# A change to a kernel

A Trainium2 kernel in raw Bass. Each change is traced through the code before it is run; then its result is given, and at the end why.

## The inputs

From the reference program:

~~~python
kernel_name = 'mk_xattn_ffn_d2_seqx_r4_875f87'
~~~

The reference program's inputs, by name, type and shape:

~~~text
x: float32 [8, 256, 256]
ctx_1024: float32 [8, 256, 256]
mask_BxSxS2_bf0: bool [8, 256, 256]
L0_xattn_Wq: float32 [256, 256]
L0_xattn_Wk: float32 [256, 256]
L0_xattn_Wv: float32 [256, 256]
L0_xattn_Wout: float32 [256, 256]
L0_xattn_b_out: float32 [256]
L0_ffn_Wg: float32 [256, 16]
L0_ffn_bg: float32 [16]
L0_ffn_bias: float32 [16]
L0_ffn_W1: float32 [16, 256, 512]
L0_ffn_b1: float32 [16, 512]
L0_ffn_W2: float32 [16, 512, 256]
L0_ffn_b2: float32 [16, 256]
L1_xattn_Wq: float32 [256, 256]
L1_xattn_bq: float32 [256]
L1_xattn_Wk: float32 [256, 256]
L1_xattn_bk: float32 [256]
L1_xattn_Wv: float32 [256, 256]
L1_xattn_bv: float32 [256]
L1_xattn_Wo: float32 [256, 256]
L1_xattn_bo: float32 [256]
L1_ffn_ln_g: float32 [256]
L1_ffn_ln_b: float32 [256]
L1_ffn_Wr: float32 [256, 7]
L1_ffn_W1: float32 [7, 256, 1024]
L1_ffn_W3: float32 [7, 256, 1024]
L1_ffn_W2: float32 [7, 1024, 256]
L1_ffn_W1s: float32 [256, 1024]
L1_ffn_W3s: float32 [256, 1024]
L1_ffn_W2s: float32 [1024, 256]
~~~

## The kernel

This version passes the check below. Parts that the changes do not touch are left out, as marked.

~~~python
from contextlib import ExitStack, contextmanager
import numpy as np
import concourse.bass as bass
from concourse import mybir
F32 = mybir.dt.float32
F32R = mybir.dt.float32r
BF16 = mybir.dt.bfloat16
I32 = mybir.dt.int32
U32 = mybir.dt.uint32
U8 = mybir.dt.uint8
ALU = mybir.AluOpType
ACT = mybir.ActivationFunctionType
AX = mybir.AxisListType
P = 128
B, S, D = 8, 256, 256
# ... lines 16 to 18 left out
DC = D // P
H = 16
DK = D // H
HPC = P // DK
LN_EPS = 1e-5
PARTS = 3
STACK_Q = (0, 0, 0, 1, 1, 2)
STACK_K = (0, 1, 2, 0, 1, 0)
KS = len(STACK_Q) * DK
G = 4
KT = KS + 2 * G
# ... lines 30 to 68 left out
    m["before"] = sb("before", [P, P], BF16)
# ... lines 70 to 77 left out
    m["block_expert"] = sb("block_expert", [P, NB0], I32)
    return m
LAST_ROWS = slice((B - 1) * TPB, NT)
def primed(eng, *signals):
    for s in signals:
        eng.sem_inc(s, 1)
def done(n):
    return n + 2
def before(n):
    return n + 1
def store_parts(eng, parts_dram, w, n, parts, stored):
    dst = parts_dram[w, bass.ds(n, 1)].rearrange("n a c p s -> p (n a c) s")
    eng.dma_start(dst, parts.rearrange("p a c s -> p (a c) s")).then_inc(stored, 16)
def load_stack(eng, stack, j, parts_dram, w, n, loaded, only=range(PARTS)):
    for r, part in enumerate((STACK_Q, STACK_K)[w]):
        if part not in only:
            continue
        src = parts_dram[w, bass.ds(n, 1), part].rearrange("n c (d h) s -> d (n c) (h s)", h=HPC)
        eng.dma_start(stack[r * DK:(r + 1) * DK, j].rearrange("d (c h) s -> d c (h s)", h=HPC), src).then_inc(loaded, 16)
def lead(eng, signal, n):
    eng.sem_inc(signal, n)
def free(u):
    return u + 1
def ready(u, n=0):
    return u + 1 + n
def attend_block(nc, m, a, layer, W, parts_dram, vals, fill, ctxT, x=None, masks=None, ye=None, constants=False, ahead=None, router=None):
    causal = masks is not None
    KINDS = (1, 0)
    biased = "bq" in W
    ctx = ExitStack()
    with ctx:
        def sb(name, shape, dt=F32):
            return ctx.enter_context(nc.sbuf_tensor(f"{name}_{layer}", shape, dt))
        signal = ctx.enter_context(signals(nc, m["resting"]))
        def sem(name):
            return signal(f"{name}_{layer}")
        pool_stepped, pool_splits = sem("pool_stepped"), [0]
        measured = sem("measured")
        def sems(name, n=2):
            return [sem(f"{name}{j}") for j in range(n)]
        RING = 2
        if ahead is None:
            wk, wv, wq, wo = (sb(n, [P, DC, D]) for n in ("wk", "wv", "wq", "wo"))
            bo = sb("bo", [P, D])
            cst = sb("cst", [P, 2, DC, S])
        else:
            wk, wv, wq, wo, bo, bias, bvb, cst = (ahead[n] for n in ("wk", "wv", "wq", "wo", "bo", "bias", "bvb", "cst"))
        qs, ks = sb("qs", [KT, 2, H, S], BF16), sb("ks", [KT, 2, H, S], BF16)
        stacks = (qs, ks)
        top_parts = sb("top_parts", [P, 2, TPB, 2, G], BF16)
        probs = sb("probs", [P, 2, G, TPB * S])
        v = sb("v", [P, 2, TPB, H, ROWS])
        o = sb("o", [P, 2, S])
        share = sb("share", [P, 2, TPB, G])
        on = sb("on", [P, 2, TPB, H, DK])
        oT = sb("oT", [P, DC, S])
        stats = sb("stats", [P, TPB, 6])
        mv = sb("mv", [P, TPB, 2])
        row_stats = sb("row_stats", [P, NT + 2 * TPB, 6])
        mean_var = sb("mean_var", [P, NT + 2 * TPB, 2])
        spread = sb("spread", [P, NT])
        bits = sb("bits", [P, NT])
        near = sb("near", [P, NT])
        rstd = sb("rstd", [P, NT])
        offset = sb("offset", [P, NT])
        warm = sb("warm", [P, 1])
        h = sb("h", [P, 2, TPB, D])
        hT = sb("hT", [P, 2, DC, S])
        full = sb("full", [P, 2, len(KINDS), DC, S])
        rest = sb("rest", [P, len(KINDS), DC, S])
        parts = sb("cut", [P, 2, len(KINDS), PARTS, DC, S], BF16)
        if ye is not None:
            back = sb("back", [P, B, TPB, 2, D])
        if fill:
            zeros = sb("zeros", [P, 2048])
        if causal:
            shut = sb("shut", [P, 2, B, TPB, S], BF16)
            flags = sb("flags", [P, 2, B * TPB * S], U8)
            later = sb("later", [P, 2, TPB, S], BF16)
        ps = ctx.enter_context(nc.psum_tensor(f"att_ps_{layer}", [P, 8, 512], F32))
# ... lines 158 to 164 stand in the diff
        spread_ready, root_ready = sem("spread_ready"), sem("root_ready")
        var_ready, root_made = sem("var_ready"), sem("root_made")
        ident_ready, minus_ready, identb_ready = sem("ident_ready"), sem("minus_ready"), sem("identb_ready")
        h_ready, h_turned, hT_ready = sem("h_ready"), sem("h_turned"), sem("hT_ready")
        made = [sem("q_made"), sem("k_made")]
        taken = [sem("q_taken"), sem("k_taken")]
        v_made, v_taken = sem("v_made"), sem("v_taken")
        parts_ready = [sem("q_parts_ready"), sem("k_parts_ready")]
        parts_stored, stacks_loaded = sems("parts_stored"), sems("stacks_loaded")
        v_ready = sem("v_ready")
        scored, reduced = sem("scored"), sem("reduced")
        top_ready, top_turned, row_ready = sem("top_ready"), sem("top_turned"), sem("row_ready")
        scoredT, exped, valued, o_ready = sem("scoredT"), sem("exped"), sem("valued"), sem("o_ready")
        o_turned, normed = sem("o_turned"), sem("normed")
        all_turned, all_taken = sem("all_turned"), sem("all_taken")
        out_made, out_taken = sem("out_made"), sem("out_taken")
        block = ctx.enter_context(nc.Block())
        AHEAD = 2 * H
        FEED, NORM = 2, 3
        MAGIC = 0x5F3759DF
        SLOTS = {0: ("k", 0), 1: ("k", 1), 3: ("rows", 0), 5: ("all", 0), 7: ("q", 0), 8: ("q", 1),
                 10: ("out", 0), 11: ("out", 1), 13: ("v", 0), 14: ("v", 1)}
        TAKEN = {2: "k", 4: "rows", 6: "all", 9: "q", 15: "v"}
        H_SLOTS = (0, 1)
        UNITS = [(0, 0, 4), (1, 0, 2), (1, 2, 2)] if causal else [(t, x, 2) for t in range(TPB) for x in (0, 2)]
        NU = len(UNITS)
        WIDE = S + P if causal else 2 * S
        def keys(qt):
            return (qt + 1) * P if causal else S
        def first_q(kt):
            return kt * P if causal else 0
        def after(at):
            n, j, r, g = at
            return (n, j, r, g + 1) if g + 1 < NG else (n + 1, 1 - j, r + j, 0)
        def prior(at):
            n, j, r, g = at
            return (n, j, r, g - 1) if g else (n - 1, 1 - j, None, NG - 1)
        def group(at):
            return at[0] * NG + at[3]
        def unit_bank(at, u):
            return SB + (at[3] * NU + u) % RING
        def fed(n):
            return not isinstance(n, int) or n + FEED < B
        def normed_ahead(n):
            return not isinstance(n, int) or n + NORM < B
        def batches(eng, batch):
            batch(0, 0, 0, True, False)
            with eng.Fori(0, (B - NORM - 1) // 2) as i:
                batch(2 * i + 1, 1, i, False, False)
                batch(2 * i + 2, 0, i + 1, False, False)
            for n in range(B - NORM, B):
                batch(n, n % 2, n // 2, False, n == B - 1)
        def by_query(at):
            return ps[:, OB + at[3] % 2, S:2 * S].rearrange("p (t x r) -> p t x r", t=TPB, x=G)
        def early(f):
            return isinstance(f, int) and f < FEED
        def place(f, bank):
            return bank + f if early(f) else XB
        def tops_at(g):
            return ps[:, MB, (g % 2) * TPB * G:(g % 2 + 1) * TPB * G].rearrange("p (t x) -> p t x", t=TPB)
        def comes(n, kind):
            if kind in ("all", "out"):
                return not (isinstance(n, int) and n == 0)
            return fed(n)
        def xres_tile(n, t):
            return m["xres"][:, bass.ds(n * TPB + t, 1), :].rearrange("p a d -> p (a d)")
        def split(eng, f, w):
            j, at = f % 2, KINDS.index(w)
            whole, r, pt = full[:, j, at], rest[:, at], parts[:, j, at]
            eng.wait_ge(taken[w], f + 1)
            if f >= 2:
                eng.wait_ge(parts_stored[j], 16 * len(KINDS) * (f // 2))
            first = eng.tensor_copy(pt[:, 0], whole)
            eng.drain()
            eng.tensor_tensor(r, whole, pt[:, 0], ALU.subtract)
            eng.drain()
            second = eng.tensor_copy(pt[:, 1], r)
            eng.drain()
            third = eng.tensor_tensor(pt[:, 2], r, pt[:, 1], ALU.subtract)
            if f == 0 and w == 0:
                first.then_inc(piece_ready, 1)
                second.then_inc(piece_ready, 1)
            third.then_inc(parts_ready[w], 1)
        def split_stepwise(pool, f, w):
            j, at = f % 2, KINDS.index(w)
            whole, r, pt = full[:, j, at], rest[:, at], parts[:, j, at]
            step = 3 * (pool_splits[0] + 1)
            pool_splits[0] += 1
            pool.wait_ge(taken[w], f + 1)
            if f >= 2:
                pool.wait_ge(parts_stored[j], 16 * len(KINDS) * (f // 2))
            pool.tensor_copy(pt[:, 0], whole).then_inc(pool_stepped, 1)
            pool.wait_ge(pool_stepped, step - 2)
            pool.tensor_tensor(r, whole, pt[:, 0], ALU.subtract).then_inc(pool_stepped, 1)
            pool.wait_ge(pool_stepped, step - 1)
# ... lines 260 to 265 stand in the diff
            eng.wait_ge(flags_loaded[f >= FEED], 16 * 2)
            eng.tensor_scalar(shut[:, :, f], masks_of(f), MASKED, None, ALU.mult)
            eng.drain()
            eng.tensor_tensor(shut[:, :, f], shut[:, :, f], later[:], ALU.add).then_inc(shut_ready, 1)
        def rows_back(eng, f):
            for loaded in back_loaded:
                eng.wait_ge(loaded, 16 * TPB * (f + 1))
        def stats_at(f, ring, t):
            return NT + ring[0] * TPB + t if ring else f * TPB + t
        def root(eng, f, n):
            def of(ap, lo=f * TPB):
                return ap[:, lo:lo + n * TPB]
            at = stats_at(f, (f % 2,) if ye is not None and f >= NORM else None, 0)
            y, off, a = of(rstd), of(offset), of(near)
            newton(eng, y, of(mean_var[:, :, 1], at), of(spread), of(bits), a)
            eng.tensor_tensor(a, of(mean_var[:, :, 0], at), y, ALU.mult)
            eng.drain()
            return eng.tensor_scalar(off, a, -1.0, None, ALU.mult)
        def newton(eng, y, var, nh, b, a):
            eng.tensor_scalar(nh, var, LN_EPS, None, ALU.add)
            eng.drain()
            eng.tensor_copy(b, nh.bitcast(I32))
            eng.tensor_scalar(nh, nh, -0.5, None, ALU.mult)
            eng.drain()
            eng.tensor_scalar(y.bitcast(I32), b, -0.5, float(MAGIC), ALU.mult, ALU.add)
            for _ in range(3):
                eng.drain()
                eng.tensor_tensor(a, y, y, ALU.mult)
                eng.drain()
                eng.tensor_tensor(a, a, nh, ALU.mult)
                eng.drain()
                eng.tensor_scalar(a, a, 1.5, None, ALU.add)
                eng.drain()
                eng.tensor_tensor(y, y, a, ALU.mult)
            eng.drain()
        @block.sync
        def _(sp):
            def load_context(f):
                if f >= 2:
                    sp.wait_ge(v_made, f - 1)
                sp.dma_start(cst[:, f % 2], ctxT.rearrange("(c p) t -> p c t", p=P)[:, :, f * S:(f + 1) * S]).then_inc(ctx_loaded[f % 2], 16)
            def load_x(part):
                tiles = (slice(0, TPB), slice(TPB, NORM * TPB), slice(NORM * TPB, NT))[part]
                sp.dma_start(m["xres"][:, tiles], x[:, tiles]).then_inc(x_loaded[part], 16)
            def load_matrix(dst, name, loaded):
                sp.dma_start(dst[:], W[name].rearrange("(c p) n -> p c n", p=P)).then_inc(loaded, 16)
            def load_flags(part):
                some = (slice(0, FEED * TPB * S), slice(FEED * TPB * S, B * TPB * S))[part]
                for w in range(2):
                    sp.dma_start(flags[:, w, some], masks[:, w, some]).then_inc(flags_loaded[part], 16)
            if x is not None:
                load_context(0)
                load_matrix(wk, "Wk", wk_loaded)
                load_x(0)
                load_matrix(wq, "Wq", wq_loaded)
                load_matrix(wv, "Wv", wv_loaded)
                load_x(1)
                if causal:
                    load_flags(0)
                load_context(1)
                sp.dma_start(bo[:], W["bo"].partition_broadcast(P)).then_inc(bo_loaded, 16)
            else:
                for loaded in ctx_loaded:
                    lead(sp, loaded, 16)
            def store(f, i, w):
                sp.wait_ge(parts_ready[w], f + 1)
                store_parts(sp, parts_dram, w, f, parts[:, f % 2, i], parts_stored[f % 2])
            def store_and_load(f, i, w):
# ... lines 334 to 352 stand in the diff
            load_context(FEED)
            store_and_load(1, 0, 1)
            store_and_load(1, 1, 0)
# ... lines 356 to 361 stand in the diff
                    store(f, i, w)
                sp.wait_ge(scoredT, (f + 1) * H)
                if f + FEED < B:
                    load_context(f + FEED)
                sp.wait_ge(parts_stored[j], 16 * len(KINDS) * (f // 2 + 1))
                for w in KINDS:
                    load_stack(sp, stacks[w], j, parts_dram, w, f, stacks_loaded[j])
            for dst, name in zip(router["rows"], router["names"]):
                sp.dma_start(dst, a[name].partition_broadcast(P)).then_inc(router["loaded"], 16)
            sp.dma_start(router["wr"][:], a[router["matrix"]].rearrange("(c p) e -> p c e", p=P)).then_inc(router["loaded"], 16)
        @block.gpsimd
        def _(pool):
            zero_parts = [buf.rearrange("r d -> (r d)").rearrange("(p f) -> p f", p=P) for buf in fill]
            def clear_rows(n):
                for part in zero_parts:
                    cols = part.shape[1] // B
                    pool.dma_start(part[:, n * cols:(n + 1) * cols], zeros[:, 0:cols]).then_inc(zeros_stored, 16)
            def gather(f, tiles=range(TPB)):
                for t in tiles:
                    for c in range(2):
                        at = m["slot_back"][:, c, f * TPB + t:f * TPB + t + 1]
                        if f:
                            pool.wait_ge(back_loaded[c], 16 * (f * TPB + t))
                        pool.indirect_dma_start(back[:, f, t, c], None, ye, bass.IndirectOffsetOnAxis(ap=at, axis=0)).then_inc(back_loaded[c], 16)
            def values(n):
                pool.wait_ge(v_taken, n + 1)
                if n >= 2:
                    pool.wait_ge(valued, (n - 1) * NG + 2)
                for t in range(TPB):
                    to = v[:, n % 2, t, :, 0:DK]
                    if biased:
                        last = pool.tensor_tensor(to, vals[:, n * TPB + t], bvb[:].rearrange("p (h d) -> p h d", h=H), ALU.add)
                    else:
                        last = pool.tensor_copy(to, vals[:, n * TPB + t])
                last.then_inc(v_ready, 1)
            def join_bias(f):
                pool.wait_ge(h_ready, f + 1)
                xt = m["xres"][:, f * TPB:(f + 1) * TPB]
                pool.tensor_tensor(xt, xt, bo[:].unsqueeze(1).to_broadcast([P, TPB, D]), ALU.add).then_inc(bo_joined, 1)
            if ye is not None:
                for f in range(NORM):
                    gather(f)
            if constants:
                pool.memset(m["ident"][:], 0.0)
                pool.drain()
                pool.affine_select(out=m["ident"][:], in_=m["ident"][:], compare_op=ALU.not_equal, fill=1.0,
                                   base=0, pattern=[[-1, P]], channel_multiplier=1).then_inc(ident_ready, 1)
                pool.memset(m["minus"][:], 0.0)
                for part in range(2):
                    pool.drain()
                    last = pool.affine_select(out=m["minus"][:], in_=m["minus"][:], compare_op=ALU.not_equal, fill=-1.0,
                                              base=-(KS + part * G), pattern=[[-1, G], [0, S]], channel_multiplier=1)
                last.then_inc(minus_ready, 1)
                pool.tensor_copy(m["identb"][:], m["ident"][:]).then_inc(identb_ready, 1)
            if causal:
                pool.memset(later[:], 0.0)
                pool.drain()
                for t in range(TPB):
                    pool.affine_select(out=later[:, 0, t], in_=later[:, 0, t], compare_op=ALU.is_ge, fill=MASKED,
                                       base=t * P, pattern=[[-1, S]], channel_multiplier=1)
                    last = pool.affine_select(out=later[:, 1, t], in_=later[:, 1, t], compare_op=ALU.is_ge, fill=MASKED,
                                              base=-t * P, pattern=[[1, S]], channel_multiplier=-1)
                last.then_inc(later_ready, 1)
            if ye is None:
                pool.memset(v[:], 1.0)
            if constants:
                pool.memset(m["ones"][:], 1.0)
                pool.memset(m["before"][:], 1.0)
                pool.drain()
                pool.affine_select(out=m["before"][:], in_=m["before"][:], compare_op=ALU.is_gt, fill=0.0,
                                   base=0, pattern=[[1, P]], channel_multiplier=-1)
            if ye is None:
                pool.drain()
            else:
                pool.wait_ge(ahead["loaded"], ahead["count"])
                pool.wait_ge(v_cleared, 1)
            values(0)
            if ye is not None:
                gather(NORM)
            if causal:
# ... lines 442 to 481 left out
        def _(dve):
            lead(dve, reduced, RING)
            lead(dve, normed, 2)
            lead(dve, out_taken, 1)
# ... lines 486 to 508 left out
            def normalize(at):
                n, j, r, g = at
                dve.wait_ge(o_turned, ready(group(at)))
                sums, dst = by_query(at)[:, :, :, DK], share[:, g % 2]
                if causal:
                    dve.tensor_scalar(dst, sums, 1e-30, None, ALU.max)
                    dve.drain()
                    dve.reciprocal(dst, dst)
                else:
                    dve.reciprocal(dst, sums)
                dve.drain()
                dve.tensor_tensor(on[:, j, :, g * G:(g + 1) * G, :], by_query(at)[:, :, :, 0:DK],
                                  dst.unsqueeze(3).to_broadcast([P, TPB, G, DK]), ALU.mult).then_inc(normed, 1)
# ... lines 522 to 528 left out
            def aggregate(n):
# ... lines 530 to 534 left out
                if isinstance(n, int) and n == B - 2:
# ... lines 536 to 612 left out
            if ye is not None:
                dve.memset(v[:], 1.0).then_inc(v_cleared, 1)
# ... lines 615 to 647 left out
        def _(act):
            lead(act, exped, RING)
            def norm_rows(f, j, t):
                if t == 0:
                    if ye is not None:
                        act.wait_ge(root_ready, f + 1)
                    elif isinstance(f, int):
# ... lines 655 to 657 left out
                    if not (isinstance(f, int) and f < 2):
# ... lines 659 to 661 left out
                if t == TPB - 1:
                    last.then_inc(h_ready, 1)
            def take_turned(f, j):
                act.wait_ge(h_turned, f + 1)
                if not (isinstance(f, int) and f < 2):
                    act.wait_ge(made[0], f - 1)
                act.activation(hT[:, j].rearrange("p c s -> p (c s)"), ps[:, place(f, OB), :], ACT.Copy).then_inc(hT_ready, 1)
            def take_whole(f, j, w):
                bank, to = place(f, (TB, SB)[w]), full[:, j, KINDS.index(w)]
                act.wait_ge(made[w], f + 1)
                if not (isinstance(f, int) and f < 2):
                    act.wait_ge(parts_ready[w], f - 1)
                if biased:
                    for c in range(DC):
                        last = act.activation(to[:, c, :], ps[:, bank, c * S:(c + 1) * S], ACT.Identity, bias=bias[:, w, c:c + 1])
                else:
                    last = act.activation(to.rearrange("p c s -> p (c s)"), ps[:, bank, :], ACT.Copy)
                last.then_inc(taken[w], 1)
            def take_values(f):
                act.wait_ge(v_made, f + 1)
                act.activation(vals[:, bass.ds(f * TPB, TPB), :, :],
                               ps[:, place(f, OB), :].rearrange("p (t h d) -> p t h d", t=TPB, h=H), ACT.Copy).then_inc(v_taken, 1)
            def take(at):
                g = at[3]
                act.wait_ge(valued, ready(group(at), 2))
                act.wait_ge(normed, free(group(at)))
                act.activation(o[:, g % 2], ps[:, OB + g % 2, 0:S], ACT.Copy).then_inc(o_ready, 1)
            def take_all(n):
                act.wait_ge(all_turned, n + 1)
                act.activation(oT[:].rearrange("p c s -> p (c s)"), ps[:, XB, :], ACT.Copy).then_inc(all_taken, 1)
            def take_unit(n, j, slot):
                kind, f = TAKEN.get(slot), n + FEED
                if kind is None or not comes(n, kind):
                    return
                if kind == "k":
                    take_whole(f, j, 1)
                elif kind == "rows":
                    take_turned(f, j)
                elif kind == "q":
                    take_whole(f, j, 0)
                elif kind == "v":
                    take_values(f)
                elif kind == "all":
                    take_all(n - 1)
            def batch(n, j, r, first, last):
                for g in range(NG):
                    at = (n, j, r, g)
                    act.wait_ge(top_turned, ready(group(at)))
                    act.activation(qs[KS:KT, j, g * G:(g + 1) * G, :], ps[KS:KT, TB, 0:S].unsqueeze(1).to_broadcast([2 * G, G, S]),
                                   ACT.Copy).then_inc(row_ready, 1)
                    if not (first and g == 0):
                        take(prior(at))
                    act.wait_ge(valued, free(group(at)))
                    for x0 in range(G):
                        slot = g * G + x0
                        take_unit(n, j, slot)
                        act.wait_ge(scoredT, ready(n * H + slot, AHEAD))
                        act.activation(probs[:, g % 2, x0, 0:WIDE], ps[:, TB + x0 % RING, 0:WIDE], ACT.Exp, scale=DK ** -0.5).then_inc(exped, 1)
                        if slot in H_SLOTS and fed(n):
                            norm_rows(n + FEED, j, H_SLOTS.index(slot))
            def square_root(f, n, k):
                some = slice(f * TPB, (f + n) * TPB)
                act.wait_ge(var_ready, k)
                act.activation(rstd[:, some], spread[:, some], ACT.Sqrt).then_inc(root_made, 1)
            if ye is not None:
                act.wait_ge(ahead["loaded"], ahead["count"])
                act.activation(warm[:], m["ident"][:, 0:1], ACT.Sqrt)
                for f in range(FEED):
                    take_whole(f, f, 1)
                    take_values(f)
            square_root(0, 1, 1)
            for f in range(FEED):
                if ye is None and f:
                    take_whole(f, f, 1)
                for t in range(TPB):
                    norm_rows(f, f, t)
                if ye is None and f == 0:
                    take_whole(f, f, 1)
                take_turned(f, f)
                if f and ye is not None:
# ... lines 742 to 749 stand in the diff
                act.activation(warm[:], offset[:, 0:1], ACT.Exp)
            batches(act, batch)
            take((B - 1, 1, None, NG - 1))
            take_all(B - 1)
        @block.tensor
        def _(pe):
            lead(pe, valued, 2)
            lead(pe, scoredT, AHEAD)
            def turn_rows(f, j):
                pe.wait_ge(h_ready, f + 1)
                for t in range(TPB):
                    for c in range(DC):
                        last = pe.transpose(ps[:, place(f, OB), c * S + t * P:c * S + (t + 1) * P], h[:, j, t, c * P:(c + 1) * P], m["ident"][:])
                last.then_inc(h_turned, 1)
            def make_queries(f, j, dh):
                if dh == 0:
                    pe.wait_ge(hT_ready, f + 1)
                for c in range(DC):
                    last = pe.matmul(ps[:, place(f, TB), dh * S:(dh + 1) * S], wq[:, c, dh * P:(dh + 1) * P], hT[:, j, c, :],
                                     start=c == 0, stop=c == DC - 1)
                if dh == DC - 1:
                    last.then_inc(made[0], 1)
            def make_keys(f, j, r, dh):
                if dh == 0:
                    pe.wait_ge(ctx_loaded[j], 16 * (r + 1))
                for c in range(DC):
                    last = pe.matmul(ps[:, place(f, SB), dh * S:(dh + 1) * S], wk[:, c, dh * P:(dh + 1) * P], cst[:, j, c, :],
                                     start=c == 0, stop=c == DC - 1)
                if dh == DC - 1:
                    last.then_inc(made[1], 1)
            def make_values(f, j, t):
                for c in range(DC):
                    last = pe.matmul(ps[:, place(f, OB), t * D:(t + 1) * D], cst[:, j, c, t * P:(t + 1) * P], wv[:, c, :],
                                     start=c == 0, stop=c == DC - 1)
                if t == TPB - 1:
                    last.then_inc(v_made, 1)
            def score(at, u):
# ... lines 787 to 793 stand in the diff
                for x1 in range(heads):
                    hd = g * G + x0 + x1
                    out = ps[:, unit_bank(at, u), x1 * 512 // heads:x1 * 512 // heads + keys(qt)]
                    last = pe.matmul(out, qs[0:KS, j, hd, qt * P:(qt + 1) * P], ks[0:KS, j, hd, 0:keys(qt)], start=True, stop=not causal)
                    if causal:
                        last = pe.matmul(out, m["identb"][:], closed(n, 0, qt, 0, keys(qt)), start=False, stop=True)
                last.then_inc(scored, 1)
            def closed(n, w, t, lo, hi):
                return shut[:, w, bass.ds(n, 1), t, lo:hi].rearrange("p a k -> p (a k)")
            def turn_tops(at):
                n, j, r, g = at
                pe.wait_ge(top_ready, ready(group(at)))
                pe.wait_ge(exped, free(n * H + g * G))
                for t in range(TPB):
                    last = pe.matmul(ps[KS:KT, TB, t * P:(t + 1) * P], top_parts[:, g % 2, t].rearrange("p a g -> p (a g)"),
                                     m["identb"][:], start=True, stop=True, tile_position=(0, KS))
                last.then_inc(top_turned, 1)
            def scoreT(at, x0):
                n, j, r, g = at
                hd = g * G + x0
                if x0 == 0:
                    pe.wait_ge(row_ready, ready(group(at)))
                if x0 == 0 and g == 0:
                    pe.wait_ge(keys_set, 1 if ye is None and isinstance(n, int) and n == 0 else 2)
                pe.wait_ge(exped, free(n * H + hd))
                col = 0
                for kt in range(TPB):
                    q0 = first_q(kt)
                    out = ps[:, TB + x0 % RING, col:col + S - q0]
                    col += S - q0
                    last = pe.matmul(out, ks[:, j, hd, kt * P:(kt + 1) * P], qs[:, j, hd, q0:S], start=True, stop=not causal)
                    if causal:
                        last = pe.matmul(out, m["identb"][:], closed(n, 1, kt, q0, S), start=False, stop=True)
                last.then_inc(scoredT, 1)
            def value(at):
                n, j, r, g = at
                if g == 0:
                    pe.wait_ge(v_ready, n + 1)
                pe.wait_ge(normed, free(group(at)))
                pe.wait_ge(exped, ready(n * H + g * G + G - 1, RING))
                for kt in range(TPB):
                    q0 = first_q(kt)
                    for x0 in range(G):
                        last = pe.matmul(ps[x0 * ROWS:(x0 + 1) * ROWS, OB + g % 2, q0:S], v[:, j, kt, g * G + x0, :],
                                         probs[:, g % 2, x0, kt * S:kt * S + S - q0], start=kt == 0, stop=kt == TPB - 1,
                                         tile_position=(0, x0 * ROWS))
                last.then_inc(valued, 1)
            def turn_o(at):
                g = at[3]
                pe.wait_ge(o_ready, ready(group(at)))
                for t in range(TPB):
                    last = pe.transpose(ps[:, OB + g % 2, S + t * P:S + (t + 1) * P], o[:, g % 2, t * P:(t + 1) * P], m["ident"][:])
                last.then_inc(o_turned, 1)
            def turn_all(n, j):
                pe.wait_ge(normed, ready(n * NG + NG - 1, 2))
                for c in range(DC):
                    for t in range(TPB):
                        last = pe.transpose(ps[:, XB, c * S + t * P:c * S + (t + 1) * P],
                                            on[:, j, t].rearrange("p h d -> p (h d)")[:, c * P:(c + 1) * P], m["ident"][:])
                last.then_inc(all_turned, 1)
            def project(n, t):
                if t == 0:
                    pe.wait_ge(all_taken, n + 1)
                for c in range(DC):
                    last = pe.matmul(ps[:, XB, t * D:(t + 1) * D], oT[:, c, t * P:(t + 1) * P], wo[:, c, :], start=c == 0, stop=c == DC - 1)
                if t == TPB - 1:
                    last.then_inc(out_made, 1)
            def feed(n, j, r, slot):
                if slot not in SLOTS or not comes(n, SLOTS[slot][0]):
                    return
                kind, half = SLOTS[slot]
                f = n + FEED
                first = isinstance(n, int) and n == 0
                if kind == "k":
                    if half == 0:
                        pe.wait_ge(v_taken, f)
                    make_keys(f, j, r + 1, half)
                elif kind == "rows":
                    pe.wait_ge(taken[1], f + 1)
                    turn_rows(f, j)
                elif kind == "all":
# ... lines 875 to 880 left out
                elif kind == "q":
# ... lines 882 to 884 left out
                elif kind == "out":
# ... lines 886 to 888 left out
                elif kind == "v":
                    if half == 0 and first:
                        pe.wait_ge(taken[0], f + 1)
                    elif half == 0:
# ... lines 893 to 926 left out
            else:
                pe.wait_ge(ahead["loaded"], ahead["count"])
# ... lines 929 to 954 left out
            if ye is None:
                for w in KINDS:
# ... lines 957 to 970 left out
def route_block(nc, m, layer, E, a, hall, router, shared=None, biases=None, rows=None, W=None, ctxT=None, ahead=None):
    ctx = ExitStack()
    with ctx:
# ... lines 974 to 976 left out
        def sem(name):
            return signal(f"{name}_r{layer}")
        def sems(name, n=2):
            return [sem(f"{name}{j}") for j in range(n)]
        capped = layer == 1
        N2 = 2 * NT
        wr, w_loaded = router["wr"], router["loaded"]
# ... lines 984 to 1020 left out
        h_ready, turned, hT_ready = sem("h_ready"), sems("turned"), sems("hT_ready")
        rows_stored = sem("rows_stored")
        logits_made = sems("logits_made")
# ... lines 1024 to 1030 left out
        def _(sp):
            if biases:
# ... lines 1033 to 1039 left out
                loaded = ahead["loaded"]
                for name in ("Wk", "Wv", "Wq", "Wo"):
                    sp.dma_start(ahead[name.lower()][:], W[name].rearrange("(c p) n -> p c n", p=P)).then_inc(loaded, 16)
                for w, name in enumerate(("bq", "bk")):
                    sp.dma_start(ahead["bias"][:, w], W[name].rearrange("(c p) -> p c", p=P), allow_slow_non_contiguous=True).then_inc(loaded, 16)
                for name in ("bo", "bv"):
                    sp.dma_start(ahead["bo" if name == "bo" else "bvb"][:], W[name].partition_broadcast(P)).then_inc(loaded, 16)
                for j in range(2):
                    sp.dma_start(ahead["cst"][:, j], ctxT.rearrange("(c p) t -> p c t", p=P)[:, :, j * S:(j + 1) * S]).then_inc(loaded, 16)
# ... lines 1049 to 1257 left out
def experts0_block(nc, m, a, rows, ye, b1, b2, b_loaded):
    ctx = ExitStack()
    with ctx:
# ... lines 1261 to 1263 left out
        def sem(name):
            return signal(f"{name}_e0")
        def sems(name, n):
            return [sem(f"{name}{j}") for j in range(n)]
# ... lines 1268 to 1287 left out
        w_loaded, x_loaded, y_stored = sems("w_loaded", RING), sems("x_loaded", RING), sems("y_stored", RING)
# ... lines 1289 to 1319 left out
        def _(act):
            lead(act, hid_ready, 2)
# ... lines 1322 to 1352 left out
        def _(dve):
            for stored in y_stored:
                lead(dve, stored, 16)
            lead(dve, y_ready, 2)
            lead(dve, xT_ready, 2)
# ... lines 1358 to 1404 left out
        def _(pe):
            lead(pe, turned, TURNED)
            lead(pe, hid_made, MADE)
            lead(pe, y_made, Y_MADE)
# ... lines 1409 to 1451 left out
def experts1_block(nc, m, a, hall, xe, ye, out, sw, sw_loaded):
    ctx = ExitStack()
    with ctx:
# ... lines 1455 to 1457 left out
        def sem(name):
            return signal(f"{name}_e1")
        def sems(name, n=2):
            return [sem(f"{name}{j}") for j in range(n)]
# ... lines 1462 to 1477 left out
        w_loaded = sems("w_loaded")
        w_high, w_cut = sem("w_high"), sem("w_cut")
        sw_high, sw_cut = sem("sw_high"), sem("sw_cut")
        shared_stored, slots_filled = sem("shared_stored"), sems("slots_filled")
# ... lines 1482 to 1487 left out
        back_loaded, joined, out_stored = [sems(f"back_loaded{n}_") for n in range(NT // 2)], sem("joined"), sem("out_stored")
# ... lines 1489 to 1528 left out
        def _(sp):
# ... lines 1530 to 1553 left out
            dst = out.rearrange("(n p) d -> p n d", p=P)
            last = S3.tiles[0]
            for p in range(last // 2):
                sp.wait_ge(joined, p + 1)
                sp.dma_start(dst[:, 2 * p:2 * p + 2], m["xres"][:, 2 * p:2 * p + 2]).then_inc(out_stored, 16)
            sp.wait_ge(joined, last // 2 + 1)
            sp.dma_start(dst[:, last:NT], m["xres"][:, last:NT]).then_inc(out_stored, 16)
            sp.wait_ge(out_stored, 16 * (last // 2 + 1))
        @block.gpsimd
        def _(pool):
# ... lines 1564 to 1571 left out
            with pool.Fori(0, E1) as e:
# ... lines 1573 to 1578 left out
                pool.sem_inc(y_free, 1)
# ... lines 1580 to 1586 left out
        def _(act):
# ... lines 1588 to 1606 left out
            def body(lot, row, following, previous):
                v = lot.v
                for u in range(UN):
# ... lines 1610 to 1622 left out
                    elif u == UN - 2 and lot is S1:
                        weights_high(FIRST, 0)
                    elif u % 2 == 0 and not lot.tiles:
# ... lines 1626 to 1629 left out
                if lot.tiles:
                    act.sem_inc(y_taken[0], 1)
# ... lines 1632 to 1636 left out
        def _(dve):
            lead(dve, w_cut, 2)
            lead(dve, mixed, 2)
            lead(dve, x_staged, 1)
# ... lines 1641 to 1685 left out
            def body(lot, row, following, previous):
                v = lot.v
                for u in range(UN):
# ... lines 1689 to 1701 left out
                    elif u == UN - 2 and lot is S1:
                        weights_rest(FIRST, 0)
                    elif u % 2 == 0 and not lot.tiles:
# ... lines 1705 to 1710 left out
                    else:
                        if u % 2:
                            for loaded in back_loaded[u // 2]:
                                dve.wait_ge(loaded, 32)
                            routed_join((u - 1, u))
                            if u < lot.tiles[0]:
                                dve.drain()
                                dve.sem_inc(joined, 1)
                if not following:
                    finish(lot)
                    dve.drain()
                    dve.sem_inc(joined, 1)
# ... lines 1723 to 1725 left out
        def _(pe):
            lead(pe, x_turned, 1)
            lead(pe, first_done, 1)
            lead(pe, second_done, 4)
# ... lines 1730 to 1741 left out
            def first(lot, u):
# ... lines 1743 to 1746 left out
                elif half == 0 and not lot.tiles:
# ... lines 1748 to 1774 left out
            def body(lot, row, following, previous):
                for u in range(UN):
# ... lines 1777 to 1779 left out
                    elif previous:
# ... lines 1781 to 1786 left out
def two_layers(nc, a, out):
    with ExitStack() as ctx:
# ... lines 1789 to 1794 left out
        parts = [nc.dram_tensor(f"parts_{layer}", (2, B, PARTS, DC, P, S), BF16, kind="Internal").ap() for layer in range(2)]
        def router_of(layer, E, matrix, names, width):
# ... lines 1797 to 1799 left out
            return {"wr": wr, "table": table, "rows": [table[:, x, :] for x in range(2)], "matrix": matrix, "names": names,
                    "loaded": signal(f"router_loaded_{layer}")}
        routers = [router_of(0, E0, "Wg", ("bg", "bias"), E0), router_of(1, E1, "Wr", ("ln_g", "ln_b"), D)]
        with nc.sbuf_tensor("vals_0", [P, NT, H, DK], F32) as vals:
            attend_block(nc, m, a, 0, W[0], parts[0], vals, (xe1,), a["ctxT"], x=a["x"], masks=a["masks"], constants=True, router=routers[0])
        with ExitStack() as layer, signals(nc, m["resting"]) as signal:
            def sb(scope, name, shape, dt=F32):
                return scope.enter_context(nc.sbuf_tensor(f"{name}_ahead", shape, dt))
            ahead = {"loaded": signal("ahead_loaded"), "count": 16 * 10}
# ... lines 1809 to 1817 left out
            with nc.sbuf_tensor("vals_1", [P, NT, H, DK], F32) as vals:
                attend_block(nc, m, a, 1, W[1], parts[1], vals, (), a["ctxT"], ye=ye0, ahead=ahead, router=routers[1])
        with nc.sbuf_tensor("hall_1", [P, NT, D], F32) as hall:
            with nc.sbuf_tensor("sw", [P, FC1, W1C], F32) as sw, signals(nc, m["resting"]) as signal:
# ... lines 1822 to 1824 left out
def lay_out(i):
    c = np.ascontiguousarray
    masks = np.stack([i["mask_BxSxS2_bf0"], i["mask_BxSxS2_bf0"].transpose(0, 2, 1)])
    def by_channel(w):
        return w.reshape(*w.shape[:-1], DC, HPC, DK).swapaxes(-1, -2).reshape(w.shape)
# ... lines 1830 to 1859 left out
~~~

## The check

Each version is built for the chip and then run in the instruction-level simulator with its race detector on. The run must end, and the outputs must be finite and agree with the reference within bounds. A version can fail by a data race, a semaphore race, a deadlock, NaN or inf, wrong values, a read of memory that it has not written, or a refusal by the build. The simulator fills memory that was never written with NaN and refuses most reads of bytes that still belong to an earlier tile.

## Change 1, to the kernel above

~~~diff
--- before.py
+++ after.py
@@ -158,7 +158,7 @@
         SB, TB, OB, MB, XB = 0, 2, 4, 6, 7
         wo_loaded, bo_loaded, bo_joined, zeros_stored = sem("wo_loaded"), sem("bo_loaded"), sem("bo_joined"), sem("zeros_stored")
         wq_loaded, wk_loaded, wv_loaded = sem("wq_loaded"), sem("wk_loaded"), sem("wv_loaded")
-        v_cleared, piece_ready, pieces_stored = sem("v_cleared"), sem("piece_ready"), sems("pieces_stored", PARTS)
+        v_cleared, piece_ready, first_loaded = sem("v_cleared"), sem("piece_ready"), sems("first_loaded")
         x_loaded, ctx_loaded, flags_loaded = sems("x_loaded", 3), sems("ctx_loaded"), sems("flags_loaded")
         back_loaded = sems("back_loaded")
         shut_ready, later_ready, keys_set = sem("shut_ready"), sem("later_ready"), sem("keys_set")
@@ -260,6 +260,12 @@
             pool.tensor_copy(pt[:, 1], r).then_inc(pool_stepped, 1)
             pool.wait_ge(pool_stepped, step)
             pool.tensor_tensor(pt[:, 2], r, pt[:, 1], ALU.subtract).then_inc(parts_ready[w], 1)
+        def first_queries(eng, c):
+            for part in range(PARTS):
+                eng.wait_ge(piece_ready if part < PARTS - 1 else parts_ready[0], part + 1 if part < PARTS - 1 else 1)
+                for r in range(len(STACK_Q)):
+                    if STACK_Q[r] == part:
+                        eng.dma_start(qs[r * DK:(r + 1) * DK, 0, c * HPC:(c + 1) * HPC], parts[:, 0, KINDS.index(0), part, c]).then_inc(first_loaded[c], 16)
         def masks_of(f):
             return flags[:].rearrange("p w (b k) -> p w b k", b=B)[:, :, f].rearrange("p w (t k) -> p w t k", t=TPB)
         def close(eng, f):
@@ -334,19 +340,10 @@
                 store(f, i, w)
                 sp.wait_ge(parts_stored[f], 16 * (i + 1))
                 load_stack(sp, stacks[w], f, parts_dram, w, f, stacks_loaded[f])
-            def first_queries():
-                for part in range(PARTS):
-                    sp.wait_ge(piece_ready if part < PARTS - 1 else parts_ready[0], part + 1 if part < PARTS - 1 else 1)
-                    dst = parts_dram[0, 0, part].rearrange("c p s -> p c s")
-                    sp.dma_start(dst, parts[:, 0, KINDS.index(0), part]).then_inc(pieces_stored[part], 16)
-                for part in range(PARTS):
-                    sp.wait_ge(pieces_stored[part], 16)
-                    load_stack(sp, qs, 0, parts_dram, 0, 0, stacks_loaded[0], (part,))
-                sp.sem_inc(parts_stored[0], 16)
             if ye is not None:
                 rows_back(sp, 0)
             store_and_load(0, 0, 1)
-            first_queries()
+            first_queries(sp, 0)
             if ye is None:
                 load_x(2)
                 load_matrix(wo, "Wo", wo_loaded)
@@ -356,6 +353,10 @@
             load_context(1 + FEED)
             if causal:
                 load_flags(1)
+            for loaded in first_loaded:
+                sp.wait_ge(loaded, 16 * len(STACK_Q))
+            lead(sp, parts_stored[0], 16)
+            lead(sp, stacks_loaded[0], 16 * len(STACK_Q))
             for f in range(FEED, B):
                 j = f % 2
                 for i, w in enumerate(KINDS):
@@ -742,8 +743,12 @@
                     square_root(NORM - 1, 1, 3)
                     act.activation(warm[:], offset[:, 0:1], ACT.Exp)
                 take_whole(f, f, 0)
+                if f == 0 and ye is not None:
+                    first_queries(act, 1)
                 if f == 0:
                     square_root(1, 1 if ye is not None else NORM - 1, 2)
+                if f == 0 and ye is None:
+                    first_queries(act, 1)
                 if ye is None:
                     take_values(f)
             if ye is None:
@@ -787,7 +792,12 @@
                 n, j, r, g = at
                 qt, x0, heads = UNITS[u]
                 if g == 0 and u == 0:
-                    pe.wait_ge(stacks_loaded[j], 16 * len(STACK_Q) * 2 * (r + 1))
+                    if isinstance(n, int) and n == 0:
+                        pe.wait_ge(stacks_loaded[j], 16 * len(STACK_K))
+                        for loaded in first_loaded:
+                            pe.wait_ge(loaded, 16 * len(STACK_Q))
+                    else:
+                        pe.wait_ge(stacks_loaded[j], 16 * len(STACK_Q) * 2 * (r + 1))
                     if causal:
                         pe.wait_ge(shut_ready, n + 1)
                 pe.wait_ge(reduced, free(group(at) * NU + u))
~~~

### Trace

1. Hunks in order.
 - Semaphores: `pieces_stored` (3) goes, `first_loaded` (2) comes.
 - New `first_queries(eng, c)`: waits on `piece_ready` and `parts_ready[0]`, then copies by DMA from `parts[:, 0, KINDS.index(0), part, c]` to `qs[r*DK:(r+1)*DK, 0, c*HPC:(c+1)*HPC]`, incrementing `first_loaded[c]`.
 - SP: the old `first_queries` (store to DRAM, load back, `sem_inc(parts_stored[0], 16)`) goes; `first_queries(sp, 0)` is called.
 - SP, before the batch loop: waits on both `first_loaded`, then `lead(sp, parts_stored[0], 16)` and `lead(sp, stacks_loaded[0], 96)`.
 - ACT: `first_queries(act, 1)`, before `square_root(1, ...)` in layer 1 and after it in layer 0.
 - PE `score`: for n = 0 it waits `stacks_loaded[0] >= 96` and both `first_loaded >= 96`; otherwise as before.

2. Is the layout right? DK = 16, HPC = 8, KS = 96. The load path reads `"n c (d h) s -> d (n c) (h s)"`, so channel partition p = d*8 + h goes to partition r*16 + d, head c*8 + h. The new source is [128, 256] in order (d h), s; the destination is [16, 8, 256] in order d, h, s. Both hold 32768 elements in the same linear order. Source and destination each step partitions in dim 0 only, as the Trainium skill's SBUF page demands. For c = 1 the heads are 8 to 15. Values are right. The two operand shapes differ in rank; every printed older DMA with a rearrange makes them equal. The builder's view of that is not printed, so it remains a small open risk.

3. Are all stacks filled? For part 0, r = 0, 1, 2; part 1, r = 3, 4; part 2, r = 5. That is six DMAs per c, so 6 * 16 = 96 on `first_loaded[c]`, equal to `16 * len(STACK_Q)`. Each waiter takes the full count, and each semaphore has only those DMAs from one engine. This closes on `pe.wait_ge(loaded, 16 * len(STACK_Q))`.

4. Are the sources written first? `split` with f = 0, w = 0 does `first.then_inc(piece_ready, 1)`, `second.then_inc(piece_ready, 1)`, `third.then_inc(parts_ready[w], 1)`. The waits are 1, 2 and `parts_ready[0] >= 1`. Both SP and ACT wait for themselves; a wait does not consume the count. Closed by the `eng.wait_ge(...)` line in `first_queries`.

5. Can the parts buffer be overwritten too early? The split of f = 2 waits `parts_stored[0] >= 16*2*1 = 32`. The key store gives 16; the other 16 come from `lead(sp, parts_stored[0], 16)`, after SP has waited for all twelve DMAs. The key store itself was waited for by `sp.wait_ge(parts_stored[f], 16 * (i + 1))`. So 32 means both reads are over. It closes.

6. Can ACT lock up? `first_queries(act, 1)` needs the split of query 0, which needs `taken[0] >= 1`, made by the preceding `take_whole(f, f, 0)`. In layer 0 `square_root(1, NORM - 1, 2)` comes first and waits for `var_ready`. The DVE order of those steps is left out; the printed lines show no cycle. ACT may issue a plain DMA (the Trainium skill's DMA page names it an HWDGE issuer).

7. Can SP lock up? Before the leads it waits for `v_made >= 1` and `>= 2`, for the parts of f = 1, and for `first_loaded`. None of these printed waits asks for a count that the leads supply; PE at n = 0 no longer needs 192. No cycle appears.

8. What are the totals on `stacks_loaded[0]`? `store_and_load(0, 0, 1)` issues six key DMAs, 96. The lead adds 96, total 192. f = 2 adds 192, total 384, which matches `16*6*2*(1 + 1)` for n = 2. Later totals agree.

9. What can satisfy the new wait `pe.wait_ge(stacks_loaded[j], 16 * len(STACK_K))`, that is 96? By count alone, either the six key DMAs (6 * 16) or the single `lead(sp, stacks_loaded[0], 96)`, or a mix. Is the lead ordered after the key DMAs complete? SP issues the key loads and does not wait on `stacks_loaded[0]` in any printed line. It waits on `first_loaded`, filled by later DMAs. The DMA page of the Trainium skill says completion is not FIFO per issuing engine, and that a later k = 1 DMA's semaphore reaching 16 says nothing about an earlier k = 16 DMA's other 15 engines. Half of `first_loaded` is from ACT's queue anyway. So whether the lead is ordered after those six completions is left open here.

10. Is the lead instead ordered after PE has passed the wait? That would need SP to wait for something PE does after `score` of n = 0, group 0. SP's waits before the leads are `v_made >= 2` in `load_context(1 + FEED)`, and `parts_ready[1] >= 2`, `parts_ready[0] >= 2` and `parts_stored[1]` in `store_and_load(1, ...)`, all of which rest on PE's `make_values`, `make_keys` and `make_queries` of f = 1. Those belong to the prologue, written to their own early banks through `place`; ACT takes them before `batches(act, batch)`. In layer 1 values are even taken at ACT's start. The exact PE prologue order is left out, but nothing printed puts the first `score` before them.

11. With the extra `first_loaded` waits on PE, SP waits on the same two semaphores, so PE and SP may both go on at that moment. If the lead were not ordered after the key DMAs, its 96 could open PE's wait while a key DMA is still landing. The old wait of 192 was the full total of DMA increments, so it raised no such question. By usual timing the keys land first, since SP has other waits in between; the run's numbers may be right, but whether the order is proved is left open here.

12. Other PE waits on the same semaphore: at n = 2, 384 is the full total, so no partial meeting. `parts_stored[0]` at 32 is also a full total. Only the n = 0 wait is in doubt.

13. Weighing: data layout, counts and source readiness hold. The fault met first is likely the wait for 96 on a semaphore that gets 96 from the key DMAs and 96 from an SP increment whose order against them is left open here. If the two are unordered, a detector that checks which increments can meet a wait should report a semaphore race. A pass remains possible if the hidden PE prologue scores early or the detector follows only the actual order; a refusal over operand ranks is less likely.

Verdict before the run: it fails with a semaphore race (chance of passing: 36 in 100).

### Result

The version passed the check. It also gave the right result on a Trainium2 chip.

## Why change 1 passed

A near version failed with a data race:

~~~text
RaceCondition: Single-core race (core 0)
READ(shut_0) without proper synchronization with prior op WRITE(shut_0) which is DVE instruction #32, but this READ is only synchronized with DVE instructions through #26.
Prior Instruction I-587 : DVE TensorTensor out=[dt.bfloat16@shut_0_set:[[8192, 128], [4096, 2], [1, 512]]] in=[dt.bfloat16@shut_0_set:[[8192, 128], [4096, 2], [1, 512]], dt.bfloat16@later_0_set:[[1024, 128], [1, 1024]]] op=AluOpType.add  update:S[shut_ready_0]++1
[cut]
~~~

From that version to this one:

~~~diff
--- before.py
+++ after.py
@@ -792,10 +792,11 @@
                 n, j, r, g = at
                 qt, x0, heads = UNITS[u]
-                if g == 0 and u == 0 and isinstance(n, int) and n == 0:
-                    pe.wait_ge(stacks_loaded[j], 16 * len(STACK_K))
-                    for loaded in first_loaded:
-                        pe.wait_ge(loaded, 16 * len(STACK_Q))
-                elif g == 0 and u == 0:
-                    pe.wait_ge(stacks_loaded[j], 16 * len(STACK_Q) * 2 * (r + 1))
+                if g == 0 and u == 0:
+                    if isinstance(n, int) and n == 0:
+                        pe.wait_ge(stacks_loaded[j], 16 * len(STACK_K))
+                        for loaded in first_loaded:
+                            pe.wait_ge(loaded, 16 * len(STACK_Q))
+                    else:
+                        pe.wait_ge(stacks_loaded[j], 16 * len(STACK_Q) * 2 * (r + 1))
                     if causal:
                         pe.wait_ge(shut_ready, n + 1)
~~~

The place that could most easily have broken is the first score of layer 0. There `score` reads the mask through `closed(n, 0, qt, 0, keys(qt))`, and DVE makes that mask with `eng.tensor_tensor(shut[:, :, f], shut[:, :, f], later[:], ALU.add).then_inc(shut_ready, 1)`.

The version keeps `pe.wait_ge(shut_ready, n + 1)` inside `if g == 0 and u == 0:`, after both branches, so n = 0 waits for 1. In the near version the same two lines fell under the `elif`, so n = 0 skipped them. Its message names a read of `shut_0` synchronized only through DVE #26, while the write, I-587, is DVE #32 and updates `shut_ready_0`. The message as printed does not name the reader; it is likely that first mask matmul on PE.

The rule comes from the code and the message: a new special case for batch 0 must keep every wait of the general path that guards a write batch 0 itself depends on, or have one that covers the same writes in its place. The Trainium skill agrees that engines synchronize only through semaphores.

The new count of 96 on `stacks_loaded[0]` raised no report in this run. The printed lines put `lead(sp, stacks_loaded[0], 16 * len(STACK_Q))` behind the key DMAs: before it SP waits for the full counts of `parts_stored[1]` and `first_loaded[0]`, later DMAs of its own queue, each spread over 16 engines like the key DMAs.

The trace in hindsight. No step visited `pe.wait_ge(shut_ready, n + 1)`. Step 1 lists only the stack waits of the last hunk, and steps 9 to 12 treat only `stacks_loaded`, `first_loaded` and `parts_stored`, with the SP waits that could order them. Reading the indentation would have shown that `if causal:` follows the inner `if`/`else` and so serves n = 0 too.

Steps 9 to 11 found that the count of 96 has two sources, but missed that SP's waits on later DMAs of its own queue put the lead behind the key DMAs. Step 13 then rested its verdict on a detector that reports a count that two sources can meet, which nothing printed shows, though it allowed that the detector might follow only the actual order. Step 11 had itself noted the evidence against a failure: SP issues the key loads first, then waits on the parts of f = 1 and on `first_loaded` before the lead. Of those waits, the ones on full counts of later DMAs of SP's own queue, `parts_stored[1]` and `first_loaded[0]`, made a pass likelier than 36. The pass alone does not prove the order; those waits of SP do, so the passing version carries no ambiguity here.

The rank question left open in step 2 is answered: the build took the DMA. The counts in steps 3, 5 and 8 recount correctly.

To carry over. When a wait is split into a first-batch case and a general case, check by indentation that every other wait under the old condition, such as the mask's, still runs in both. Report a count that two sources can meet as a possible fault, and weigh it by whether waits put one source behind the other, those on full counts of later DMAs of the same queue and engines included.
